# A change to a kernel

A Trainium2 kernel in raw Bass. Each change is traced through the code before it is run; then its result is given, and at the end why.

## The inputs

From the reference program:

~~~python
kernel_name = 'mk_adj_preln_d2_adj_r2_4a706d'
_drawn_inputs = setup_inputs
def setup_inputs(seed: int=0):
    np.random.seed(seed)
    _w = jnp.asarray
    def _rec_inputs():
        import jax
        import jax.numpy as jnp
        _gk = jax.random.key(seed)
        x = -0.0002928 + 1 * jax.random.normal(jax.random.fold_in(_gk, 1), (32, 256, 256), jnp.float32)
        _a = jax.random.bernoulli(jax.random.fold_in(_gk, 2), 0.015625, (32, 256, 256))
        _a = jnp.logical_or(_a, jnp.swapaxes(_a, -1, -2))
        _a = jnp.logical_or(_a, jnp.eye(256, dtype=bool))
        adj = _a.astype(jnp.int32)
        return (x, adj)
    x, adj = _rec_inputs()
    def _L0_gnn_setup():
        import jax, jax.numpy as jnp
        import numpy as np
        ALPHA = 0.2
        def _leaky(x):
            return jnp.where(x >= 0, x, ALPHA * x)
        key = jax.random.key(seed)
        k1, k2, k3, k4 = jax.random.split(key, 4)
        B, N, F_in, F_out = (4, 1024, 256, 256)
        h = jax.random.normal(k1, (B, N, F_in), dtype=jnp.float32)
        W = jax.random.normal(k2, (F_in, F_out), dtype=jnp.float32) * 0.05
        a = jax.random.normal(k3, (2 * F_out, 1), dtype=jnp.float32) * 0.05
        adj = jax.random.randint(k4, (B, N, N), 0, 2, dtype=jnp.int32)
        return {'h': h, 'W': W, 'a': a, 'adj': adj}
    _L0_gnn_all = _L0_gnn_setup()
    _L0_gnn_in = {k: v for k, v in _L0_gnn_all.items() if k in ('W', 'a')}
    del _L0_gnn_all
    def _L1_gnn_setup():
        import jax, jax.numpy as jnp
        import numpy as np
        B, N, H, NH = (8, 512, 256, 8)
        DK = H // NH
        key = jax.random.key(seed)
        ks = jax.random.split(key, 6)
        x = jax.random.normal(ks[0], (B, N, H), dtype=jnp.float32)
        adj = jax.random.randint(ks[1], (B, N, N), 0, 2, dtype=jnp.int32)
        adj = jnp.maximum(adj, jnp.eye(N, dtype=jnp.int32)[None])
        s = 1.0 / np.sqrt(H)
        Wq = jax.random.normal(ks[2], (H, H), dtype=jnp.float32) * s
        Wk = jax.random.normal(ks[3], (H, H), dtype=jnp.float32) * s
        Wv = jax.random.normal(ks[4], (H, H), dtype=jnp.float32) * s
        Wg = jax.random.normal(ks[5], (H, 2 * H), dtype=jnp.float32) * (1.0 / np.sqrt(2 * H))
        bg = jnp.zeros((H,), dtype=jnp.float32)
        return {'x': x, 'adj': adj, 'Wq': Wq, 'Wk': Wk, 'Wv': Wv, 'Wg': Wg, 'bg': bg}
    _L1_gnn_all = _L1_gnn_setup()
    _L1_gnn_in = {k: v for k, v in _L1_gnn_all.items() if k in ('Wq', 'Wk', 'Wv', 'Wg', 'bg')}
    del _L1_gnn_all
    return {'x': x, 'adj': adj, 'L0_gnn_W': _L0_gnn_in['W'], 'L0_gnn_a': _L0_gnn_in['a'], 'L1_gnn_Wq': _L1_gnn_in['Wq'], 'L1_gnn_Wk': _L1_gnn_in['Wk'], 'L1_gnn_Wv': _L1_gnn_in['Wv'], 'L1_gnn_Wg': _L1_gnn_in['Wg'], 'L1_gnn_bg': _L1_gnn_in['bg']}
def setup_inputs(seed=0):
    import zlib
    import numpy as np
    out = dict(_drawn_inputs(seed))
    spreads = {'L1_gnn_bg': (0.0, 0.539)}
    factors = {}
    for name, (base, spread) in spreads.items():
        noise = np.random.default_rng([zlib.crc32(name.encode()), seed]).standard_normal(out[name].shape)
        drawn = base * np.exp(spread * noise) if base else spread * noise
        out[name] = jnp.asarray(drawn.astype(out[name].dtype))
    for name, factor in factors.items():
        out[name] = (out[name] * factor).astype(out[name].dtype)
    return out
~~~

## The kernel

This version passes the check below. Parts that the changes do not touch are left out, as marked.

~~~python
import concourse.bass as bass
from concourse import mybir
from contextlib import ExitStack
def gnn_kernel(nc: bass.Bass, x, adj, w0, a0, wq, wk, wv, wg, bg, out):
    f32, f32r, bf16, i32 = mybir.dt.float32, mybir.dt.float32r, mybir.dt.bfloat16, mybir.dt.int32
    ALU = mybir.AluOpType
    ACT = mybir.ActivationFunctionType
    B, N, F = x.shape
    P = 128
    NH = 8
    DK = F // NH
    PAIRS = B // 2
    T = 2 * N // P
    NT = 2 * N
    FT = F // P
    HG = P // DK
    UN = 2 * NH
    NEG = -1e30
    BIG = 3e38
    SLOPE = 0.2
    EPS = 1e-5
    EMAX = 1e18
    SCALE = float(DK) ** -0.5
    KR = 3 * DK
    KM = KR + 2
    FIRST = 3
    PTS = 6
    x_v = x.rearrange("(n a) (i p) c -> n p (a i) c", a=2, p=P)
    adj_v = adj.rearrange("(n a) (i p) c -> n p (a i) c", a=2, p=P)
    out_v = out.rearrange("(n a) (i p) c -> n p (a i) c", a=2, p=P)
    ctx = ExitStack()
    with ctx:
        def sb(name, shape, dt):
            return ctx.enter_context(nc.sbuf_tensor(name, shape, dt))
        def sem(name):
            return ctx.enter_context(nc.semaphore(name))
        def sems(name, n):
            return [sem(f"{name}{k}") for k in range(n)]
        ident = sb("ident", [P, P], f32)
# ... lines 40 to 49 left out
        X = sb("X", [P, T, F], f32)
        ADJ = sb("ADJ", [P, T, N], i32)
        CL = sb("CL", [P, T, N], bf16)
        CLT = sb("CLT", [P, T, N], bf16)
        M1 = [sb(f"M1_{k}", [P, T, N], bf16) for k in range(2)]
        MN = [sb(f"MN_{k}", [P, T, N], bf16) for k in range(2)]
        XN = sb("XN", [P, T, F], f32)
        HTh, HTl = sb("HTh", [P, FT, NT], f32r), sb("HTl", [P, FT, NT], f32r)
        WH = sb("WH", [P, T, F + 2], f32)
        E0 = sb("E0", [P, T, N], f32)
        OUT = sb("OUT", [P, T, F], f32)
# ... lines 61 to 63 left out
        PRK = sb("PRK", [P, FT, NT], f32)
        QS = [sb(f"QS_{k}", [P, NH, NT], f32r) for k in range(2)]
        KS = [sb(f"KS_{k}", [P, NH, NT], f32r) for k in range(2)]
        V = [sb(f"V_{k}", [P, T, F], f32) for k in range(2)]
# ... lines 68 to 76 left out
        NM = sb("NM", [P, T, NH], f32)
        MH, ML = sb("MH", [NH, N], f32r), sb("ML", [NH, N], f32r)
        PT = [sb(f"PT{k}", [P, 2 * N], f32) for k in range(PTS)]
        RI = sb("RI", [P, FT, N], f32)
        C = sb("C", [P, FT, NT], f32)
        Ch, Cl = sb("Ch", [P, FT, NT], f32r), sb("Cl", [P, FT, NT], f32r)
        D = sb("D", [P, FT, NT], f32)
        G = sb("G", [P, FT, NT], f32)
        PR = [[WH[:, :, :].rearrange("p t f -> p (t f)")[:, 0:FT * NT].rearrange("p (f n) -> p f n", f=FT),
               E0[:, :, :].rearrange("p (f t) n -> p f (t n)", f=FT)],
              [PRK[:, :, :], G[:, :, :]]]
        def bank(name):
            return ctx.enter_context(nc.psum_tensor(name, [P, 512], f32))
        G0, G1, S0, S1, T0, T1, BC, BR = [bank(n) for n in ("G0", "G1", "S0", "S1", "T0", "T1", "BC", "BR")]
        SB, TB = [S0, S1], [T0, T1]
        c_made, w_in, a_in, wa_made, w_tr, w_hi, w_lo, ks_ones, bg_neg = [
            sem(n) for n in ("c_made", "w_in", "a_in", "wa_made", "w_tr", "w_hi", "w_lo", "ks_ones", "bg_neg")]
        x_in, adj_in, out_done = sem("x_in"), sem("adj_in"), sem("out_done")
        stacked = sems("stacked", 2)
        max_in = sems("max_in", 2)
        ln_bst, ln_mv, ln_log, ln_rstd, ln_xn = [sems(n, 2) for n in ("ln_bst", "ln_mv", "ln_log", "ln_rstd", "ln_xn")]
        h_t, h_hi, h_lo = sems("h_t", 4), sems("h_hi", 4), sems("h_lo", 4)
# ... lines 99 to 105 left out
        qk_mm, qk_hi, qk_lo = sem("qk_mm"), sem("qk_hi"), sem("qk_lo")
        v_mm, v_out = sem("v_mm"), sem("v_out")
# ... lines 108 to 113 left out
        z_mm, z_exp = sem("z_mm"), sem("z_exp")
        g_cut, g_log, g_made, gd_made, r_made = [sem(n) for n in ("g_cut", "g_log", "g_made", "gd_made", "r_made")]
        r_t, fin = sem("r_t"), sem("fin")
        def count(pair, k=1, per=1):
            base, off = pair
            c = off * per + k
            if base is None:
                return c if off >= 0 else 0
            rows = base if per == 1 else base * per
            return rows + c if c else rows
        def of_unit(pair, u):
            return count(pair, u // 4 + 1, 4)
        held = [0]
        def hold(dve, pair):
            if pair[0] is not None:
                held[0] = (held[0] + 1) % 64
                dve.memset(tiny[:, held[0]:held[0] + 1], 0.0)
        def pipeline(eng, body):
            for n in range(FIRST):
                body((None, n), n % 2, n >= 0, n >= 1, n >= 2, True)
            with eng.Fori(FIRST, PAIRS - 2, 2) as i:
                for d in (0, 1):
                    body((i, d), (FIRST + d) % 2, True, True, True, True)
            for n in range(PAIRS - 1, PAIRS + 2):
                body((None, n), n % 2, n < PAIRS, n <= PAIRS, True, n + 1 < PAIRS)
        def following(pair):
            return pair[0], pair[1] + 1
        def prev(pair, n=1):
            return pair[0], pair[1] - n
        def pair_index(pair):
            base, off = pair
            return off if base is None else base + off if off else base
        block = ctx.enter_context(nc.Block())
        @block.sync
        def _(sp):
            stage = {"wq": XN[:, 0:2, :], "wk": XN[:, 2:4, :], "wv": E0[:, 0:2, :]}
            sp.dma_start(X[:, :, :], x_v[0]).then_inc(x_in, 16)
            sp.dma_start(ADJ[:, :, :], adj_v[0]).then_inc(adj_in, 16)
            sp.dma_start(WH[:, 0:2, 0:F], w0.rearrange("(f p) o -> p f o", p=P)).then_inc(a_in, 16)
            sp.dma_start(E0[:, 2:4, :], a0.rearrange("(j o) u -> u j o", j=2).broadcast_to([P, 2, F])).then_inc(a_in, 16)
            for name, w in (("wq", wq), ("wk", wk), ("wv", wv)):
                sp.dma_start(stage[name], w.rearrange("(f p) c -> p f c", p=P)).then_inc(w_in, 16)
            sp.dma_start(G[:, :, :], wg.rearrange("(f p) c -> p f c", p=P)).then_inc(w_in, 16)
            with nc.allow_non_contiguous_dma(reason="256 numbers, once"):
                sp.dma_start(rstd[:, 0:2], bg.rearrange("(f p) -> p f", p=P)).then_inc(a_in, 16)
            def maximum_rows(a, pair, par):
                sp.wait_ge(m_hi, count(pair, a + 1, 2))
                sp.dma_start(QS[par][KR:KR + 1, :, a * N:(a + 1) * N].bitcast(f32), MH[:, :].bitcast(f32)).then_inc(max_in[a], 16)
                sp.wait_ge(m_lo, count(pair, a + 1, 2))
                sp.dma_start(QS[par][KR + 1:KR + 2, :, a * N:(a + 1) * N].bitcast(f32), ML[:, :].bitcast(f32)).then_inc(max_in[a], 16)
            def stack(n, pair, par, between=None):
                dst, rows = ((QS, (0, 0, 1)), (KS, (0, 1, 0)))[n]
                for part in (0, 1):
                    sp.wait_ge((qk_hi, qk_lo)[part], count(pair, 2 * n + 2, 4))
                    for j in range(3):
                        if rows[j] == part:
                            for g in range(HG):
                                if n == 0 and j == 1 and g == 0 and between is not None:
                                    maximum_rows(1, between, 1 - par)
                                sp.dma_start(dst[par][j * DK:(j + 1) * DK, g:NH:HG, :].bitcast(f32),
                                             PR[n][part][g * DK:(g + 1) * DK, :, :]).then_inc(stacked[n], 16)
            def body(i, par, A, Bs, Cs, more):
                b, c = prev(i), prev(i, 2)
                if A and more:
                    sp.wait_ge(adj_cut, count(i))
                    sp.wait_ge(mn_made, count(i))
                    sp.dma_start(ADJ[:, :, :], adj_v[pair_index(following(i))]).then_inc(adj_in, 16)
                if Bs:
                    maximum_rows(0, b, 1 - par)
                if Cs:
                    for h in range(2):
                        sp.wait_ge(fin, count(c, h + 1, 2))
                        sp.dma_start(out_v[pair_index(c)][:, 2 * h:2 * h + 2, :],
                                     OUT[:, 2 * h:2 * h + 2, :]).then_inc(out_done, 16)
                if A and more:
                    sp.wait_ge(x1_kept, count(i))
                    sp.wait_ge(ln_xn[1], count(i))
                    sp.dma_start(X[:, :, :], x_v[pair_index(following(i))]).then_inc(x_in, 16)
                if A:
                    stack(0, i, par, b if Bs else None)
                    stack(1, i, par)
                elif Bs:
                    maximum_rows(1, b, 1 - par)
            pipeline(sp, body)
            sp.wait_ge(out_done, 2 * 16 * PAIRS)
        @block.gpsimd
        def _(pool):
# ... lines 201 to 209 left out
            def over(column, n):
                return column.broadcast_to([P, T, n])
            def normalise(pair):
                pool.wait_ge(ln_rstd[0], count(pair))
                pool.wait_ge(h_t[3], count(prev(pair)))
                pool.tensor_tensor(XN[:, :, :], X[:, :, :], over(mv[:, :, 0:1], F), ALU.subtract).then_inc(xn_sub, 1)
                pool.wait_ge(xn_sub, count(pair))
                pool.tensor_tensor(XN[:, :, :], XN[:, :, :], over(rstd[:, :].rearrange("p (t u) -> p t u", u=1), F),
                                   ALU.mult).then_inc(ln_xn[0], 1)
            def c_low(a, pair):
                s = slice(a * N, (a + 1) * N)
                pool.wait_ge(c_hi, count(pair, a + 1, 2))
                pool.tensor_tensor(Cl[:, :, s], C[:, :, s], Ch[:, :, s].bitcast(f32), ALU.subtract).then_inc(c_lo, 1)
            def difference(a, pair, par):
                s = slice(a * N, (a + 1) * N)
                if a == 0:
                    pool.wait_ge(r_t, count(prev(pair), 2, 2))
                pool.tensor_tensor(D[:, :, s], H2h[par][:, :, s].bitcast(f32), C[:, :, s], ALU.subtract).then_inc(d_sub, 1)
                pool.wait_ge(d_sub, count(pair, a + 1, 2))
                pool.tensor_tensor(D[:, :, s], D[:, :, s], H2l[par][:, :, s].bitcast(f32), ALU.add).then_inc(d_made, 1)
            def body(i, par, A, Bs, Cs, more):
                b, c = prev(i), prev(i, 2)
                if Cs:
                    c_low(1, c)
                if A:
                    for a in range(2):
                        pool.wait_ge(e0_rinv, count(i, a + 1, 2))
                        pool.tensor_tensor(WH[:, 2 * a:2 * a + 2, 0:F], WH[:, 2 * a:2 * a + 2, 0:F],
                                           ri0[:, 2 * a:2 * a + 2].rearrange("p (t u) -> p t u", u=1).broadcast_to([P, 2, F]),
                                           ALU.mult).then_inc(wh_norm, 1)
                if Cs:
                    difference(1, c, par)
                if A:
                    for h in range(2):
                        pool.wait_ge(hp_x, count(i, h + 1, 2))
                        s = slice(2 * h, 2 * h + 2)
                        pool.tensor_tensor(X[:, s, :], X[:, s, :], XN[:, s, :], ALU.add).then_inc(x1_made, 1)
                    if more:
                        normalise(following(i))
                if Bs:
                    c_low(0, b)
                    difference(0, b, 1 - par)
# ... lines 252 to 254 left out
        def _(act):
# ... lines 256 to 267 left out
            def inv_std(k, pair):
                act.wait_ge(ln_mv[k], count(pair))
                act.activation(rstd[:, :], mv[:, :, 1], ACT.Ln, bias=eps[:, 0:1]).then_inc(ln_log[k], 1)
                act.wait_ge(ln_log[k], count(pair))
                act.activation(rstd[:, :], rstd[:, :], ACT.Exp, scale=-0.5).then_inc(ln_rstd[k], 1)
            def relu_hi(layer, f, pair, dst):
                act.wait_ge(h_t[2 * layer + f], count(pair))
                act.activation(dst[:, f, :], (G0, G1)[f][:, :], ACT.Relu).then_inc(h_hi[2 * layer + f], 1)
            def exps(u, pair):
                act.wait_ge(st_mm[u % 4], of_unit(pair, u))
                if u >= PTS:
                    act.wait_ge(pv_mm, count(pair, (u - PTS) // 4 + 1, 4))
                else:
                    act.wait_ge(pv_mm, count(prev(pair), (max(w for w in range(UN) if w % PTS == u)) // 4 + 1, 4))
                act.activation(PT[u % PTS][:, :], TB[u % 2][:, :], ACT.Exp, scale=SCALE).then_inc(p_exp[u % 4], 1)
            def inv_sum(a, pair):
                act.wait_ge(pv_mm, count(pair, 2 * a + 2, 4))
                act.wait_ge(c_out, count(pair if a else prev(pair), 1 if a else 2, 2))
                act.activation(RI[:, :, :].rearrange("p f n -> p (f n)"), BR[:, :], ACT.Ln).then_inc(r_log, 1)
                act.wait_ge(r_log, count(pair, a + 1, 2))
                act.activation(RI[:, :, :], RI[:, :, :], ACT.Exp, scale=-1.0).then_inc(r_inv, 1)
            def c_high(a, pair):
                act.wait_ge(c_out, count(pair, a + 1, 2))
                act.activation(Ch[:, :, a * N:(a + 1) * N], C[:, :, a * N:(a + 1) * N], ACT.Copy).then_inc(c_hi, 1)
            def gate_exp(o, pair):
                act.wait_ge(z_mm, count(pair, o + 1, 2))
                act.activation(G[:, o, :], (BC, BR)[o][:, :], ACT.Exp, bias=nbg[:, o:o + 1], scale=-1.0).then_inc(z_exp, 1)
            def gate_log(o, pair):
                act.wait_ge(g_cut, count(pair, o + 1, 2))
                act.activation(G[:, o, :], G[:, o, :], ACT.Ln).then_inc(g_log, 1)
            def gate_inv(o, pair):
                act.wait_ge(g_log, count(pair, o + 1, 2))
                act.activation(G[:, o, :], G[:, o, :], ACT.Exp, scale=-1.0).then_inc(g_made, 1)
            def column_mask(t, pair):
                act.wait_ge(wh_out, count(pair, t + 1, 4))
                act.activation(E0[:, t, :], E0[:, t, :], ACT.Identity, bias=WH[:, t, F + 1:F + 2]).then_inc(e0_add, 1)
            def column_exps(a, pair):
                act.wait_ge(e0_leaky, count(pair, a + 1, 2))
                for t in (2 * a, 2 * a + 1):
                    last = act.activation(E0[:, t, :], E0[:, t, :], ACT.Exp, bias=ngm[:, t:t + 1], accum_out=rs0[:, t:t + 1])
                last.then_inc(e0_exp, 1)
            def value_out(n, pair, par):
                act.wait_ge(v_mm, count(pair, n + 1, 2))
                act.activation(V[par][:, 2 * n:2 * n + 2, :].rearrange("p t f -> p (t f)"), (G0, G1)[n][:, :], ACT.Copy).then_inc(v_out, 1)
            def qk_high(n, pair):
                act.wait_ge(qk_mm, count(pair, n + 1, 4))
                act.activation(PR[n // 2][0][:, n % 2, :].bitcast(f32r), (G0, G1)[n % 2][:, :], ACT.Copy).then_inc(qk_hi, 1)
            def product_out(t, pair):
                act.wait_ge(wh_mm, count(pair, t + 1, 4))
                if t == 0:
                    act.wait_ge(stacked[0], count(prev(pair), 192, 192))
                act.activation(WH[:, t, :], (G1, G0)[t % 2][:, 0:F + 2], ACT.Copy).then_inc(wh_out, 1)
            def body(i, par, A, Bs, Cs, more):
                b, c = prev(i), prev(i, 2)
# ... lines 322 to 324 left out
                for n in range(8):
                    if Cs:
                        exps(NH + n, c)
                    if A and n in (2, 3):
                        relu_hi(0, n - 2, i, HTh)
                    if A and n == 4:
                        act.wait_ge(adj_t, count(i))
# ... lines 332 to 346 left out
                if A:
                    column_exps(0, i)
                    column_exps(1, i)
                if Cs:
                    gate_exp(0, c)
                    gate_log(0, c)
                    gate_inv(0, c)
                    gate_exp(1, c)
                    gate_log(1, c)
                    gate_inv(1, c)
                if A:
                    for h in range(2):
                        act.wait_ge(hp_mm, count(i, h + 1, 2))
                        act.activation(XN[:, 2 * h:2 * h + 2, :].rearrange("p t f -> p (t f)"), (G0, G1)[h][:, :], ACT.Relu,
                                       scale=1.0 - SLOPE).then_inc(hp_relu, 1)
# ... lines 362 to 383 left out
                        inv_std(0, following(i))
                if Bs:
                    inv_sum(0, b)
                    c_high(0, b)
            inv_std(0, (None, 0))
            pipeline(act, body)
        @block.vector
        def _(dve):
# ... lines 392 to 395 left out
            for j in range(2):
                for f in range(FT):
                    dve.tensor_tensor_reduce(out=C[:, j, f * F:(f + 1) * F], in0=WH[:, f, 0:F], in1=E0[:, 2 + j, :], scale=1.0, scalar=0.0,
                                             op0=ALU.mult, op1=ALU.add, accum_out=WH[:, f, F + j:F + j + 1]).then_inc(wa_made, 1)
            dve.tensor_scalar(nbg[:, :], rstd[:, 0:2], -1.0, None, ALU.mult).then_inc(bg_neg, 1)
            for n, (ps, hi, lo) in enumerate(((S0, wqh, wql), (S1, wkh, wkl), (T0, wvh, wvl))):
                dve.wait_ge(w_hi, n + 1)
# ... lines 403 to 412 left out
            def stats(k, src, pair, tiles):
                for t in tiles:
                    last = dve.bn_stats(bst[:, t, :], src[:, t, :])
                if t < T - 1:
                    return
                last.then_inc(ln_bst[k], 1)
                dve.wait_ge(ln_bst[k], count(pair))
                dve.wait_ge(ln_xn[1 - k], count(pair if k else prev(pair)))
                hold(dve, pair)
                for t in range(T):
                    last = dve.bn_aggr(mv[:, t, :], bst[:, t, :])
                last.then_inc(ln_mv[k], 1)
            def relu_lo(layer, pair, dst, hi):
                for f in range(FT):
                    dve.wait_ge(h_hi[2 * layer + f], count(pair))
                    dve.scalar_tensor_tensor(out=dst[:, f, :], in0=(G0, G1)[f][:, :], scalar=0.0, in1=hi[:, f, :].bitcast(f32),
                                             op0=ALU.max, op1=ALU.subtract).then_inc(h_lo[2 * layer + f], 1)
            def qk_low(n, pair):
                dve.wait_ge(qk_hi, count(pair, n + 1, 4))
                dve.tensor_tensor(PR[n // 2][1][:, n % 2, :].bitcast(f32r), (G0, G1)[n % 2][:, :],
                                  PR[n // 2][0][:, n % 2, :], ALU.subtract).then_inc(qk_lo, 1)
            def score_max(u, pair, par):
                a, h = u // NH, u % NH
                if u == 0:
                    dve.wait_ge(s_mm[u % 4], of_unit(pair, u))
                    dve.wait_ge(m_t, count(prev(pair), 2, 2))
                    hold(dve, pair)
                else:
                    dve.wait_ge(s_mm[u % 4], of_unit(pair, u))
                    hold(dve, pair)
                for t in range(2):
                    ps = SB[u % 2][:, t * N:(t + 1) * N]
                    last = dve.tensor_tensor_reduce(out=ps, in0=ps, in1=MN[par][:, 2 * a + t, :],
                                                    scale=-1.0, scalar=BIG, op0=ALU.add, op1=ALU.min,
                                                    accum_out=NM[:, 2 * a + t, h:h + 1])
                last.then_inc(s_max[u % 4], 1)
            def max_parts(a, pair, ps):
                dve.wait_ge(m_t, count(pair, a + 1, 2))
                dve.wait_ge(max_in[1 - a], count(pair if a else prev(pair), 32, 32))
                dve.tensor_copy(MH[:, :], ps[0:NH, 0:N]).then_inc(m_hi, 1)
                dve.wait_ge(m_hi, count(pair, a + 1, 2))
                dve.tensor_tensor(ML[:, :], ps[0:NH, 0:N], MH[:, :].bitcast(f32), ALU.subtract).then_inc(m_lo, 1)
            def attention_out(a, pair):
                dve.wait_ge(r_inv, count(pair, a + 1, 2))
                if a == 0:
                    dve.wait_ge(z_mm, count(prev(pair), 2, 2))
                    dve.wait_ge(r_made, count(prev(pair), 2, 2))
                    dve.wait_ge(c_lo, count(prev(pair), 2, 2))
                dve.tensor_tensor(C[:, :, a * N:(a + 1) * N], BC[:, :].rearrange("p (f n) -> p f n", f=FT), RI[:, :, :],
                                  ALU.mult).then_inc(c_out, 1)
            def gate_cut(o, pair):
                dve.wait_ge(z_exp, count(pair, o + 1, 2))
                dve.tensor_scalar(G[:, o, :], G[:, o, :], EMAX, 1.0, ALU.min, ALU.add).then_inc(g_cut, 1)
            def mix_product(o, pair):
                dve.wait_ge(d_made, count(pair, 2, 2))
                dve.wait_ge(g_made, count(pair, o + 1, 2))
                dve.tensor_tensor(D[:, o, :], D[:, o, :], G[:, o, :], ALU.mult).then_inc(gd_made, 1)
            def mix_sum(o, pair):
                dve.wait_ge(gd_made, count(pair, o + 1, 2))
                dve.tensor_tensor(D[:, o, :], D[:, o, :], C[:, o, :], ALU.add).then_inc(r_made, 1)
            def output(h, pair, par):
                dve.wait_ge(r_t, count(pair, h + 1, 2))
                if h == 0:
                    dve.wait_ge(out_done, count(prev(pair), 32, 32))
                dve.tensor_tensor(OUT[:, 2 * h:2 * h + 2, :].rearrange("p t f -> p (t f)"), (G0, G1)[h][:, :],
                                  X1[par][:, 2 * h:2 * h + 2, :].rearrange("p t f -> p (t f)"), ALU.add).then_inc(fin, 1)
            def residual(h, pair):
                dve.wait_ge(hp_relu, count(pair, h + 1, 2))
                at = X[:, 2 * h:2 * h + 2, :].rearrange("p t f -> p (t f)")
                dve.scalar_tensor_tensor(out=at, in0=(G0, G1)[h][:, :], scalar=SLOPE, in1=at,
                                         op0=ALU.mult, op1=ALU.add).then_inc(hp_x, 1)
            def column_inverse(a, pair):
                dve.wait_ge(e0_exp, count(pair, a + 1, 2))
                dve.reciprocal(ri0[:, 2 * a:2 * a + 2], rs0[:, 2 * a:2 * a + 2]).then_inc(e0_rinv, 1)
            def body(i, par, A, Bs, Cs, more):
                b, c = prev(i), prev(i, 2)
                bp = 1 - par
                if A:
# ... lines 491 to 495 left out
                    dve.tensor_scalar(MN[par][:, :, :], ADJ[:, :, :], 0.0, NEG, ALU.is_equal, ALU.mult).then_inc(mn_made, 1)
                    relu_lo(0, i, HTl, HTh)
                    dve.wait_ge(clt_made, count(i))
                    dve.wait_ge(stacked[0], count(b, 192, 192))
                    dve.tensor_scalar(E0[:, :, :], CLT[:, :, :], 0.0, NEG, ALU.is_le, ALU.mult).then_inc(m0_made, 1)
                if Bs:
                    dve.wait_ge(mn_made, count(b))
                    score_max(0, b, bp)
                    score_max(1, b, bp)
                if Cs:
                    attention_out(1, c)
                if Bs:
                    score_max(2, b, bp)
                    score_max(3, b, bp)
                if A:
                    dve.wait_ge(sib_t, count(i))
                    dve.wait_ge(e0_add, count(i, 4, 4))
                    hold(dve, i)
# ... lines 514 to 518 left out
                    dve.wait_ge(e0_max, count(i))
                    dve.tensor_scalar(nm0[:, :], mx0[:, :], -1.0, None, ALU.mult).then_inc(e0_nm, 1)
                    dve.wait_ge(e0_nm, count(i))
                    dve.scalar_tensor_tensor(out=ngm[:, :], in0=nm0[:, :], scalar=SLOPE, in1=nm0[:, :], op0=ALU.mult,
# ... lines 523 to 525 left out
                        e0 = E0[:, 2 * a:2 * a + 2, :].rearrange("p t n -> p (t n)")
                        dve.scalar_tensor_tensor(out=e0, in0=e0, scalar=SLOPE, in1=e0, op0=ALU.mult, op1=ALU.max).then_inc(e0_leaky, 1)
                if Bs:
                    score_max(4, b, bp)
                if A:
                    column_inverse(0, i)
                if Bs:
                    score_max(5, b, bp)
                if A:
                    column_inverse(1, i)
                if Cs:
                    gate_cut(0, c)
                if Bs:
                    score_max(6, b, bp)
                    score_max(7, b, bp)
                    max_parts(0, b, S0)
                if Cs:
                    gate_cut(1, c)
                if A:
                    residual(0, i)
                if Cs:
                    mix_product(0, c)
                if A:
                    residual(1, i)
                if Cs:
                    mix_sum(0, c)
                if A:
                    dve.wait_ge(x1_made, count(i, 1, 2))
                    stats(1, X, i, (0, 1))
                if Bs:
                    score_max(NH, b, bp)
                if A:
                    dve.wait_ge(x1_made, count(i, 2, 2))
                    stats(1, X, i, (2, 3))
# ... lines 560 to 593 left out
                    qk_low(1, i)
                if Bs:
                    score_max(NH + 7, b, bp)
                    max_parts(1, b, S0)
                if A:
                    qk_low(2, i)
                    qk_low(3, i)
                if Bs:
                    attention_out(0, b)
# ... lines 603 to 606 left out
        def _(pe):
# ... lines 608 to 617 left out
            pe.wait_ge(ks_ones, 1)
            def split(ps, tiles, first, end, late=3, only=None):
                orders = (((0, 2), (1, 2)), ((0, 3),)) if late == 3 else (((0, 2), (0, 3)), ((1, 2),))
                for n, products_ in enumerate(orders):
                    if only is None or only == n:
                        for k, tile in enumerate(tiles):
                            for m, (l, r) in enumerate(products_):
                                last = pe.matmul(ps, tile[l], tile[r], start=first and n + k + m == 0,
                                                 stop=end and n == 1 and k == len(tiles) - 1)
                return last
            def feature_transposes(layer, f, ps):
                for t in range(T):
                    last = pe.transpose(ps[:, t * P:(t + 1) * P], XN[:, t, f * P:(f + 1) * P], ident[:, :])
                last.then_inc(h_t[2 * layer + f], 1)
            def scores(u, pair, par):
                a, h = u // NH, u % NH
                if u == 0:
                    for s in stacked:
                        pe.wait_ge(s, count(pair, 192, 192))
                if u % NH == 0:
                    pe.wait_ge(m_lo, count(pair if u else prev(pair), 1 if u else 2, 2))
                if u >= 2:
                    pe.wait_ge(s_max[(u - 2) % 4], of_unit(pair, u - 2))
                else:
                    pe.wait_ge(s_max[(UN + u - 2) % 4], of_unit(prev(pair), UN + u - 2))
                for t in range(2):
                    last = pe.matmul(SB[u % 2][:, t * N:(t + 1) * N], QS[par][0:KR, h, a * N + t * P:a * N + (t + 1) * P],
                                     KS[par][0:KR, h, a * N:(a + 1) * N], start=True, stop=True)
                last.then_inc(s_mm[u % 4], 1)
            def scores_t(u, pair, par):
                a, h = u // NH, u % NH
                if h == 0:
                    pe.wait_ge(max_in[a], count(pair, 32, 32))
                    pe.wait_ge(m1_made, count(pair))
                if u >= 2:
                    pe.wait_ge(p_exp[(u - 2) % 4], of_unit(pair, u - 2))
                else:
                    pe.wait_ge(p_exp[(UN + u - 2) % 4], of_unit(prev(pair), UN + u - 2))
                ps = TB[u % 2]
                pe.matmul(ps[:, :], identb[:, :], M1[par][:, 2 * a:2 * a + 2, :].rearrange("p t n -> p (t n)"),
                          start=True, stop=False)
                for t in range(2):
                    last = pe.matmul(ps[:, t * N:(t + 1) * N], KS[par][0:KM, h, a * N + t * P:a * N + (t + 1) * P],
                                     QS[par][0:KM, h, a * N:(a + 1) * N], start=False, stop=(t == 1))
                last.then_inc(st_mm[u % 4], 1)
            def weighted(g, pair, par):
                a, o = g // 2, g % 2
                if o == 0:
                    if a == 0:
                        pe.wait_ge(z_exp, count(prev(pair), 2, 2))
                    else:
                        pe.wait_ge(c_out, count(pair, 1, 2))
                for rhs_ones in (False, True):
                    ps = BR if rhs_ones else BC
                    for t in range(2):
                        for k in range(HG):
                            u = 4 * g + k
                            if t == 0 and not rhs_ones:
                                pe.wait_ge(p_exp[u % 4], of_unit(pair, u))
                            lhs = ones[:, :] if rhs_ones else V[par][:, 2 * a + t, o * P + k * DK:o * P + (k + 1) * DK]
                            last = pe.matmul(ps[k * DK:(k + 1) * DK, o * N:(o + 1) * N], lhs, PT[u % PTS][:, t * N:(t + 1) * N],
                                             start=(t == 0), stop=(t == 1))
                last.then_inc(pv_mm, 1)
            def max_transposes(a, pair):
                for u in range(NH * a + 4, NH * a + NH):
                    pe.wait_ge(s_max[u % 4], of_unit(pair, u))
                for t in range(2):
                    last = pe.transpose(S0[0:NH, t * P:(t + 1) * P], NM[:, 2 * a + t, :], ident[:, :])
                last.then_inc(m_t, 1)
            def gate(o, half, par, only=None):
                hi, lo = (H2h[par], H2l[par]) if half == "x" else (Ch, Cl)
                k = FT if half == "x" else 0
                return split((BC, BR)[o][:, :], [(wgh[:, f + k, o * P:(o + 1) * P], wgl[:, f + k, o * P:(o + 1) * P],
                                                  hi[:, f, :], lo[:, f, :]) for f in range(FT)],
                             half == "x", half == "c", only=only)
            def products(t, pair):
                s = slice(t * P, (t + 1) * P)
                split((G1, G0)[t % 2][:, 0:F + 2], [(HTh[:, f, s], HTl[:, f, s], w0h[:, f, :], w0l[:, f, :]) for f in range(FT)],
                      True, True).then_inc(wh_mm, 1)
            def values(n, pair, par):
                pe.wait_ge(qk_lo, count(pair, n + 3, 4))
                for t in (2 * n, 2 * n + 1):
                    s = slice(t * P, (t + 1) * P)
                    last = split((G0, G1)[n][:, (t % 2) * F:(t % 2 + 1) * F],
                                 [(H2h[par][:, f, s], H2l[par][:, f, s], wvh[:, f, :], wvl[:, f, :]) for f in range(FT)], True, True)
                last.then_inc(v_mm, 1)
# ... lines 704 to 716 left out
            def graph_sum(a, pair):
                pe.wait_ge(wh_norm, count(pair, a + 1, 2))
                for t in range(2):
                    for j in range(2):
                        last = pe.matmul((G0, G1)[a][:, t * F:(t + 1) * F], E0[:, 2 * a + j, t * P:(t + 1) * P],
                                         WH[:, 2 * a + j, 0:F], start=(j == 0), stop=(j == 1))
                last.then_inc(hp_mm, 1)
            def result_transposes(h):
                for t in (2 * h, 2 * h + 1):
                    for f in range(FT):
                        last = pe.transpose((G0, G1)[h][:, (t % 2) * F + f * P:(t % 2) * F + (f + 1) * P],
                                            D[:, f, t * P:(t + 1) * P], ident[:, :])
                last.then_inc(r_t, 1)
            def body(i, par, A, Bs, Cs, more):
# ... lines 731 to 735 left out
                for n in range(8):
                    if Cs:
                        scores_t(NH + n, c, par)
                    if A and n in (2, 3):
                        if n == 2:
                            pe.wait_ge(ln_xn[0], count(i))
                        pe.wait_ge(v_out, count(b, n - 1, 2))
                        feature_transposes(0, n - 2, (G0, G1)[n - 2])
                    if Cs and n == 4:
# ... lines 745 to 759 left out
                        else:
                            pe.wait_ge(wh_out, count(i, t - 1, 4))
                        products(t, i)
                if Bs:
                    scores(0, b, bp)
                    scores(1, b, bp)
                if Cs:
                    weighted(3, c, par)
                if Bs:
                    scores(2, b, bp)
                    scores(3, b, bp)
                if A:
                    pe.wait_ge(wh_out, count(i, 2, 4))
                    products(3, i)
                    for t in range(T):
                        pe.wait_ge(wh_out, count(i, max(t + 1, 3), 4))
                        last = pe.transpose(G1[:, t * P:(t + 1) * P], WH[:, t, F:F + 1].broadcast_to([P, P]), ident[:, :])
                    last.then_inc(sib_t, 1)
# ... lines 778 to 783 left out
                    pe.wait_ge(c_lo, count(c, 2, 2))
                    gate(0, "c", par, only=1).then_inc(z_mm, 1)
                if Bs:
                    scores(4, b, bp)
                    scores(5, b, bp)
                if Cs:
                    gate(1, "c", par).then_inc(z_mm, 1)
                if Bs:
                    scores(6, b, bp)
                    scores(7, b, bp)
                if A:
                    graph_sum(0, i)
                if Bs:
                    max_transposes(0, b)
                if A:
                    pe.wait_ge(e0_max, count(i))
                    graph_sum(1, i)
                if Bs:
                    scores(NH, b, bp)
                    scores(NH + 1, b, bp)
                    scores_t(0, b, bp)
                    scores_t(1, b, bp)
                    scores(NH + 2, b, bp)
                    scores_t(2, b, bp)
                    scores_t(3, b, bp)
                if Cs:
                    pe.wait_ge(r_made, count(c, 2, 2))
                    for h in range(2):
                        if A:
                            pe.wait_ge(hp_x, count(i, h + 1, 2))
                        result_transposes(h)
                if Bs:
                    scores(NH + 3, b, bp)
                    pe.wait_ge(v_out, count(b, 2, 2))
                    weighted(0, b, bp)
                if A:
                    pe.wait_ge(ln_xn[1], count(i))
                    for f in range(FT):
# ... lines 822 to 828 left out
                for n in range(4):
# ... lines 830 to 834 left out
                    if Bs:
                        if n < 2:
                            scores_t(6 + n, b, bp)
                            scores(NH + 6 + n, b, bp)
                        if n == 1:
                            weighted(1, b, bp)
                            max_transposes(1, b)
            pipeline(pe, body)
_INS = ["x", "adj", "L0_gnn_W", "L0_gnn_a", "L1_gnn_Wq", "L1_gnn_Wk", "L1_gnn_Wv", "L1_gnn_Wg", "L1_gnn_bg"]
def kernel(**inputs):
# ... lines 845 to 850 left out
    for name in _INS:
        a = _np.ascontiguousarray(inputs[name])
        arrays[f"in_{name}"] = a
        args.append(nc.dram_tensor(f"in_{name}", a.shape, _mybir.dt.from_np(a.dtype), kind="ExternalInput").ap())
    shape = inputs["x"].shape
    args.append(nc.dram_tensor("out_dram", shape, _mybir.dt.from_np(_np.dtype("float32")), kind="ExternalOutput").ap())
# ... lines 857 to 860 left out
~~~

## The check

Each version is built for the chip and then run in the instruction-level simulator with its race detector on. The run must end, and the outputs must be finite and agree with the reference within bounds. A version can fail by a data race, a semaphore race, a deadlock, NaN or inf, wrong values, a read of memory that it has not written, or a refusal by the build. The simulator fills memory that was never written with NaN and refuses most reads of bytes that still belong to an earlier tile.

## Change 1, to the kernel above

~~~diff
--- before.py
+++ after.py
@@ -24,6 +24,7 @@
     KR = 3 * DK
     KM = KR + 2
     FIRST = 3
+    HEADS = [g + HG * f for g in range(HG) for f in range(FT)]
     PTS = 6
     x_v = x.rearrange("(n a) (i p) c -> n p (a i) c", a=2, p=P)
     adj_v = adj.rearrange("(n a) (i p) c -> n p (a i) c", a=2, p=P)
@@ -92,7 +93,7 @@
         c_made, w_in, a_in, wa_made, w_tr, w_hi, w_lo, ks_ones, bg_neg = [
             sem(n) for n in ("c_made", "w_in", "a_in", "wa_made", "w_tr", "w_hi", "w_lo", "ks_ones", "bg_neg")]
         x_in, adj_in, out_done = sem("x_in"), sem("adj_in"), sem("out_done")
-        stacked = sems("stacked", 2)
+        stacked = [sems(n, HG) for n in ("q_stacked", "k_stacked")]
         max_in = sems("max_in", 2)
         ln_bst, ln_mv, ln_log, ln_rstd, ln_xn = [sems(n, 2) for n in ("ln_bst", "ln_mv", "ln_log", "ln_rstd", "ln_xn")]
         h_t, h_hi, h_lo = sems("h_t", 4), sems("h_hi", 4), sems("h_lo", 4)
@@ -162,16 +163,15 @@
                 sp.wait_ge(m_lo, count(pair, a + 1, 2))
                 sp.dma_start(QS[par][KR + 1:KR + 2, :, a * N:(a + 1) * N].bitcast(f32), ML[:, :].bitcast(f32)).then_inc(max_in[a], 16)
             def stack(n, pair, par, between=None):
-                dst, rows = ((QS, (0, 0, 1)), (KS, (0, 1, 0)))[n]
-                for part in (0, 1):
-                    sp.wait_ge((qk_hi, qk_lo)[part], count(pair, 2 * n + 2, 4))
+                dst, parts = ((QS, (0, 0, 1)), (KS, (0, 1, 0)))[n]
+                sp.wait_ge(qk_hi, count(pair, 2 * n + 2, 4))
+                sp.wait_ge(qk_lo, count(pair, 2 * n + 2, 4))
+                for g in range(HG):
                     for j in range(3):
-                        if rows[j] == part:
-                            for g in range(HG):
-                                if n == 0 and j == 1 and g == 0 and between is not None:
-                                    maximum_rows(1, between, 1 - par)
-                                sp.dma_start(dst[par][j * DK:(j + 1) * DK, g:NH:HG, :].bitcast(f32),
-                                             PR[n][part][g * DK:(g + 1) * DK, :, :]).then_inc(stacked[n], 16)
+                        sp.dma_start(dst[par][j * DK:(j + 1) * DK, g:NH:HG, :].bitcast(f32),
+                                     PR[n][parts[j]][g * DK:(g + 1) * DK, :, :]).then_inc(stacked[n][g], 16)
+                    if g == 1 and between is not None:
+                        maximum_rows(1, between, 1 - par)
             def body(i, par, A, Bs, Cs, more):
                 b, c = prev(i), prev(i, 2)
                 if A and more:
@@ -315,7 +315,8 @@
             def product_out(t, pair):
                 act.wait_ge(wh_mm, count(pair, t + 1, 4))
                 if t == 0:
-                    act.wait_ge(stacked[0], count(prev(pair), 192, 192))
+                    for g in range(HG):
+                        act.wait_ge(stacked[0][g], count(prev(pair), 48, 48))
                 act.activation(WH[:, t, :], (G1, G0)[t % 2][:, 0:F + 2], ACT.Copy).then_inc(wh_out, 1)
             def body(i, par, A, Bs, Cs, more):
                 b, c = prev(i), prev(i, 2)
@@ -325,6 +326,8 @@
                 for n in range(8):
                     if Cs:
                         exps(NH + n, c)
+                        if n == 1:
+                            c_high(0, c)
                     if A and n in (2, 3):
                         relu_hi(0, n - 2, i, HTh)
                     if A and n == 4:
@@ -347,15 +350,19 @@
                 if A:
                     column_exps(0, i)
                     column_exps(1, i)
+                if Bs:
+                    for g in range(HG):
+                        act.wait_ge(stacked[1][g], count(b, 48, 48))
                 if Cs:
                     gate_exp(0, c)
                     gate_log(0, c)
                     gate_inv(0, c)
                     gate_exp(1, c)
-                    gate_log(1, c)
-                    gate_inv(1, c)
-                if A:
-                    for h in range(2):
+                for h in range(2):
+                    if h and Cs:
+                        gate_log(1, c)
+                        gate_inv(1, c)
+                    if A:
                         act.wait_ge(hp_mm, count(i, h + 1, 2))
                         act.activation(XN[:, 2 * h:2 * h + 2, :].rearrange("p t f -> p (t f)"), (G0, G1)[h][:, :], ACT.Relu,
                                        scale=1.0 - SLOPE).then_inc(hp_relu, 1)
@@ -384,7 +391,6 @@
                         inv_std(0, following(i))
                 if Bs:
                     inv_sum(0, b)
-                    c_high(0, b)
             inv_std(0, (None, 0))
             pipeline(act, body)
         @block.vector
@@ -432,7 +438,7 @@
                 dve.tensor_tensor(PR[n // 2][1][:, n % 2, :].bitcast(f32r), (G0, G1)[n % 2][:, :],
                                   PR[n // 2][0][:, n % 2, :], ALU.subtract).then_inc(qk_lo, 1)
             def score_max(u, pair, par):
-                a, h = u // NH, u % NH
+                a, h = u // NH, HEADS[u % NH]
                 if u == 0:
                     dve.wait_ge(s_mm[u % 4], of_unit(pair, u))
                     dve.wait_ge(m_t, count(prev(pair), 2, 2))
@@ -496,16 +502,16 @@
                     dve.tensor_scalar(MN[par][:, :, :], ADJ[:, :, :], 0.0, NEG, ALU.is_equal, ALU.mult).then_inc(mn_made, 1)
                     relu_lo(0, i, HTl, HTh)
                     dve.wait_ge(clt_made, count(i))
-                    dve.wait_ge(stacked[0], count(b, 192, 192))
+                    for g in range(HG):
+                        dve.wait_ge(stacked[0][g], count(b, 48, 48))
                     dve.tensor_scalar(E0[:, :, :], CLT[:, :, :], 0.0, NEG, ALU.is_le, ALU.mult).then_inc(m0_made, 1)
                 if Bs:
                     dve.wait_ge(mn_made, count(b))
-                    score_max(0, b, bp)
-                    score_max(1, b, bp)
+                    for u in range(3):
+                        score_max(u, b, bp)
                 if Cs:
                     attention_out(1, c)
                 if Bs:
-                    score_max(2, b, bp)
                     score_max(3, b, bp)
                 if A:
                     dve.wait_ge(sib_t, count(i))
@@ -527,19 +533,18 @@
                         dve.scalar_tensor_tensor(out=e0, in0=e0, scalar=SLOPE, in1=e0, op0=ALU.mult, op1=ALU.max).then_inc(e0_leaky, 1)
                 if Bs:
                     score_max(4, b, bp)
+                    score_max(5, b, bp)
                 if A:
                     column_inverse(0, i)
                 if Bs:
-                    score_max(5, b, bp)
+                    score_max(6, b, bp)
                 if A:
                     column_inverse(1, i)
-                if Cs:
-                    gate_cut(0, c)
-                if Bs:
-                    score_max(6, b, bp)
+                if Bs:
                     score_max(7, b, bp)
                     max_parts(0, b, S0)
                 if Cs:
+                    gate_cut(0, c)
                     gate_cut(1, c)
                 if A:
                     residual(0, i)
@@ -547,13 +552,13 @@
                     mix_product(0, c)
                 if A:
                     residual(1, i)
-                if Cs:
-                    mix_sum(0, c)
+                if Bs:
+                    score_max(NH, b, bp)
                 if A:
                     dve.wait_ge(x1_made, count(i, 1, 2))
                     stats(1, X, i, (0, 1))
-                if Bs:
-                    score_max(NH, b, bp)
+                if Cs:
+                    mix_sum(0, c)
                 if A:
                     dve.wait_ge(x1_made, count(i, 2, 2))
                     stats(1, X, i, (2, 3))
@@ -594,9 +599,11 @@
                     qk_low(1, i)
                 if Bs:
                     score_max(NH + 7, b, bp)
+                if A:
+                    qk_low(2, i)
+                if Bs:
                     max_parts(1, b, S0)
                 if A:
-                    qk_low(2, i)
                     qk_low(3, i)
                 if Bs:
                     attention_out(0, b)
@@ -630,10 +637,10 @@
                     last = pe.transpose(ps[:, t * P:(t + 1) * P], XN[:, t, f * P:(f + 1) * P], ident[:, :])
                 last.then_inc(h_t[2 * layer + f], 1)
             def scores(u, pair, par):
-                a, h = u // NH, u % NH
-                if u == 0:
-                    for s in stacked:
-                        pe.wait_ge(s, count(pair, 192, 192))
+                a, h = u // NH, HEADS[u % NH]
+                if u < NH and u % 2 == 0:
+                    pe.wait_ge(stacked[0][h % HG], count(pair, 48, 48))
+                    pe.wait_ge(stacked[1][h % HG], count(pair, 48, 48))
                 if u % NH == 0:
                     pe.wait_ge(m_lo, count(pair if u else prev(pair), 1 if u else 2, 2))
                 if u >= 2:
@@ -760,17 +767,18 @@
                         else:
                             pe.wait_ge(wh_out, count(i, t - 1, 4))
                         products(t, i)
-                if Bs:
-                    scores(0, b, bp)
-                    scores(1, b, bp)
+                    if Bs and n > 4:
+                        scores(n - 5, b, bp)
                 if Cs:
                     weighted(3, c, par)
                 if Bs:
-                    scores(2, b, bp)
                     scores(3, b, bp)
                 if A:
                     pe.wait_ge(wh_out, count(i, 2, 4))
                     products(3, i)
+                if Bs:
+                    scores(4, b, bp)
+                if A:
                     for t in range(T):
                         pe.wait_ge(wh_out, count(i, max(t + 1, 3), 4))
                         last = pe.transpose(G1[:, t * P:(t + 1) * P], WH[:, t, F:F + 1].broadcast_to([P, P]), ident[:, :])
@@ -784,17 +792,16 @@
                     pe.wait_ge(c_lo, count(c, 2, 2))
                     gate(0, "c", par, only=1).then_inc(z_mm, 1)
                 if Bs:
-                    scores(4, b, bp)
                     scores(5, b, bp)
+                    scores(6, b, bp)
                 if Cs:
                     gate(1, "c", par).then_inc(z_mm, 1)
                 if Bs:
-                    scores(6, b, bp)
                     scores(7, b, bp)
+                if Bs:
+                    max_transposes(0, b)
                 if A:
                     graph_sum(0, i)
-                if Bs:
-                    max_transposes(0, b)
                 if A:
                     pe.wait_ge(e0_max, count(i))
                     graph_sum(1, i)
@@ -803,9 +810,11 @@
                     scores(NH + 1, b, bp)
                     scores_t(0, b, bp)
                     scores_t(1, b, bp)
+                    scores_t(2, b, bp)
                     scores(NH + 2, b, bp)
-                    scores_t(2, b, bp)
                     scores_t(3, b, bp)
+                    pe.wait_ge(v_out, count(b, 2, 2))
+                    weighted(0, b, bp)
                 if Cs:
                     pe.wait_ge(r_made, count(c, 2, 2))
                     for h in range(2):
@@ -814,8 +823,6 @@
                         result_transposes(h)
                 if Bs:
                     scores(NH + 3, b, bp)
-                    pe.wait_ge(v_out, count(b, 2, 2))
-                    weighted(0, b, bp)
                 if A:
                     pe.wait_ge(ln_xn[1], count(i))
                     for f in range(FT):
@@ -836,7 +843,7 @@
                         if n < 2:
                             scores_t(6 + n, b, bp)
                             scores(NH + 6 + n, b, bp)
-                        if n == 1:
+                        elif n == 2:
                             weighted(1, b, bp)
                             max_transposes(1, b)
             pipeline(pe, body)
~~~

### Trace

1. Hunks in order:
   - `HEADS` is new, a permutation of heads.
   - `stacked` goes from 2 semaphores to 2×4.
   - SP `stack` loops g outside j, waits `qk_hi` and `qk_lo` up front, and sends `maximum_rows(1)` after g=1.
   - ACT `product_out` waits on four semaphores. `c_high(0)` moves from the end of one body to n==1 of the next. Waits on `stacked[1]` come before the `G` writes. `gate_log(1)` and `gate_inv(1)` move between the two `hp_mm` steps.
   - DVE: head order in `score_max`, four waits before the `E0` mask, and `score_max`, `gate_cut`, `mix_sum` and `qk_low(2)` reordered.
   - PE: `scores` waits per group, `scores(0..2)` enter the n loop, `scores(4)`, `scores(6)` and `max_transposes(0)` shift, `weighted(0)` moves ahead of `result_transposes`, `weighted(1)` and `max_transposes(1)` go to n==2.

2. Semaphore counts. Each `stacked[n][g]` takes three DMAs of 16, so 48 per pair, and `count(pair, 48, 48)` gives 48 for pair 0, 96 for pair 1 and 768 for pair 15. For `prev` of pair 0 it gives 0. Can pair i+1 raise a semaphore before pair i reached 48(i+1)? The next `stack(0)` needs `qk_hi` of pair i+1, which follows `product_out`, and that waits all four `stacked[0]` of pair i. The next `stack(1)` follows `qk_high(2)`, after ACT's new waits on all four `stacked[1]`. The Trainium skill (DMA) says only the full 16 per DMA means landed; the waits ask for full sums. No mixture is possible.

3. Heads. With DK=32, HG=4, FT=2, `HEADS` is 0,4,1,5,2,6,3,7. `dst[par][..., g:NH:HG, :]` writes heads g and g+4. The wait at even u<8 uses `h % HG`: u=0 gives 0, u=2 gives 1, u=4 gives 2, u=6 gives 3; the odd u shares its group. Units 8 to 15 come after all four waits on PE. `score_max` uses the same `HEADS`, so `NM[..., h]` gets the matching head. `scores_t` and `weighted` keep natural heads; only the maximum depends on the permuted order. All 8 columns are written before `max_transposes`, which waits the last four units, one per `s_max` semaphore.

4. `PR` reuse. `PR[1][1]` is `G`. `gate_exp(0, c)` overwrites it while group 3 of `stack(1, b)` may still be read, since `scores(6, b)` now follows gate 0. ACT's `act.wait_ge(stacked[1][g], count(b, 48, 48))` stands directly before it under `if Bs`. With n=1, `Cs` is false but the wait still runs and protects `qk_high(2, 1)` on `PRK`; `qk_low(2)` and `qk_low(3)` on DVE wait `qk_hi` from behind it. In trip PAIRS+1 there is no b, and pair c was waited in the trip before. `WH` and `E0` have their four waits in `product_out` and before the mask. Covered.

5. `maximum_rows(1, between)` after g=1. It waits `m_hi` and `m_lo` at 2 of pair b, made by `max_parts(1, b)`. DVE does `qk_low(2)` first, needing `qk_product(2)` and ACT's copy, while PE performs `max_transposes(1)` at n==2. `max_parts(1)` also waits `max_in[0]` of b, sent by SP early in its body. No cycle among printed waits. `stack(1)` passes `between=None`, so nothing is sent twice.

6. `c_high(0)` moved. Pool ends body i with `c_low(0, b)` waiting `c_hi`, now raised in ACT's body i+1 at n==1. Does ACT need Pool before that? Pool has already issued `normalise(following(i))`; `exps(8)` and `exps(9)` need `st_mm` and `pv_mm` at 1, not Pool. Order on `c_hi` stays half 0, then half 1, because half 1 needs `weighted(3)`, later. At trip PAIRS+1 `Cs` holds, so pair 15 gets its half 0.

7. `Ch`, `C` and `H2` reuse after the delay. `c_high(0, c)` waits `c_out`, and `attention_out(0)` waits the earlier `z_mm` and `c_lo` at 2, so the former `Ch` readers are done. `difference(0, b)` reads `H2h` of b late, yet `d_made`, `mix_product`, `r_made` and PE's wait before `result_transposes` precede the later feature transposes that would lead to overwriting that parity. Ordered.

8. `gate_cut(0)` now follows `max_parts(0)`. DVE needs `scores(5..7)` and `max_transposes(0)`; PE reaches these after `gate(1, "c")`, which needs no `g_cut`, and `max_transposes(0)` now precedes `graph_sum(0)` and its `wh_norm`. ACT sits in `gate_log(0)` meanwhile; `e0_exp` was issued before. Then `hp_relu(0)`, `gate_log(1)`, `gate_inv(1)`, `hp_relu(1)` match DVE's cut(0), cut(1), residual(0), product(0), residual(1). `score_max(5)` ahead of `column_inverse(0)` needs `c_lo` at 2, which Pool makes before its `e0_rinv` wait. No ring.

9. `scores(0..2)` at n=5,6,7. `scores(2)` waits `s_max` of unit 0, hence DVE past `clt_made` and the mask. ACT takes `adj_t` at n==4, before PE's n=7 work matters; `exps(14)` and `exps(15)` need `pv_mm` at 3. Which bank holds the adjacency transposes stands in lines left out; if it were S0 or S1 the earlier `scores(0)` could meet ACT's read. This cannot be settled.

10. `weighted(0, b)` earlier. It waits `v_out` 2, `z_exp` of c at 2 (freeing `BC` and `BR`) and `p_exp` for units 0..3; `scores_t(2)` waits unit 0, `scores_t(3)` unit 1, both issued before it. If ACT's unseen lines waited for `fin` of c before `exps(3, b)`, a ring would form; those lines are left out, so no claim is made. `stats(1)` finishes before DVE's unseen part, so `ln_mv[1]` does not depend on `r_t`.

11. `mix_sum(0)` later: `gd_made` at 1 is unchanged and `r_made` still counts in order. `weighted(1)` at n==2 reads `V` of b, of the other parity from `values(n, i)`. `max_transposes(1)` writes S0 only after the last units' `s_max`, and `qk_low(2)` touches G0.

12. Weighing: no printed line yields a fault. The riskiest new access is `gate_exp` into `G` before group 3's scores, closed by ACT's four `stacked[1]` waits. The remaining doubt lies in the left-out bank of the adjacency transposes and the ACT order around `exps`. The forecast is a pass.

Verdict before the run: it passes the check (chance of passing: 70 in 100).

### Result

The version passed the check.

## Why change 1 passed

A near version failed with a data race:

~~~text
RaceCondition: Single-core race (core 0)
WRITE(G) without proper synchronization with prior op READ(G) that updates k_stacked3 to 80, but this WRITE only waited on k_stacked3 >= 48. The prior op is SDMA packets on HWDGE queue of SP (qSPDynamicHW) engines 0,1,2,3,4,5,6,7,8,9,10,11,12,13,14,15 (#63 on engine 0).
Prior Instruction I-135 :  SP DMACopy out=[dt.float32@KS_1_set+132608:[[4096, 32], [2048, 2], [1, 512]]] in=[dt.float32@G_set+98304:[[1024, 32], [512, 2], [1, 512]]] queue=qSPDynamicHW mode=Copy oob_is_err=True cce_op=AluOpType.bypass single_packet=False ant_dge_precooked=False  update:S[k_stacked3]+=16
[cut]
~~~

From that version to this one (the hunks that bear on the fault; 7 others are left out):

~~~diff
--- before.py
+++ after.py
@@ -351,4 +351,7 @@
                     column_exps(0, i)
                     column_exps(1, i)
+                if Bs:
+                    for g in range(HG):
+                        act.wait_ge(stacked[1][g], count(b, 48, 48))
                 if Cs:
                     gate_exp(0, c)
~~~

The easiest place to break is `G`, which is both a gate buffer and `PR[1][1]`, the low part of K that `stack(1, ...)` reads by DMA. Before the change, unit 0 of `scores` waited `count(pair, 192, 192)` on both stacked semaphores, and PE issued it ahead of the gates. `z_mm` therefore implied that every K DMA was done.

Now units 0, 2, 4 and 6 each wait for one group, and `scores(6, b, bp)` comes after `gate(0, "c", par, only=1).then_inc(z_mm, 1)`. That increment of `z_mm` says nothing about group 3 of pair b.

The near version lacked ACT's `act.wait_ge(stacked[1][g], count(b, 48, 48))`. Its message shows the result. The DMA of `G_set+98304` reads partition 96 (98304/1024), which is g=3. It takes `k_stacked3` to 80 = 48 + 2·16, the second DMA (j=1) of pair 1. The write had waited only for 48, pair 0's total. The writer is not named; it is likely `gate_exp(0, c)` in trip 2, with c=0 and b=1.

The added wait asks for 96 on that trip, before `gate_exp`. The rule comes from the message; the Trainium skill's DMA page agrees that only the full completion count shows the transfer is done. Chip behaviour: not run.

The trace in hindsight. The forecast was right. Step 4 decided it: it named `G` as `PR[1][1]`, group 3 as the late reader, and ACT's four `stacked[1]` waits as the closing line. The near version's message confirms that pair.

Step 8 is false where it says of "`scores(5..7)` and `max_transposes(0)`" that "PE reaches these after `gate(1, "c")`". `scores(5, b, bp)` and `scores(6, b, bp)` are issued before that gate; only `scores(7, b, bp)` and `max_transposes(0, b)` follow it. Its finding of no ring still stands.

Steps 5, 9 and 10 rested partly on left-out lines. The pass settles, for the simulator, step 9's doubt about the adjacency bank and step 10's about a ring through `fin`.

To carry over. When one wait for all DMAs of a staged buffer is split into waits per group, check every later writer of that buffer that relied on the old wait through another engine's semaphore, as `gate_exp` did for `G` through `z_mm`.
